# A change to a kernel

A Trainium2 kernel in raw Bass. Each change is traced through the code before it is run; then its result is given, and at the end why.

## The inputs

The reference program's inputs, by name, type and shape:

~~~text
L0_attn_x: float32 [4, 2048, 512]
L0_attn_norm_w: float32 [512]
L0_attn_in_proj_w: float32 [2320, 512]
L0_attn_conv_w: float32 [1280, 4]
L0_attn_conv_b: float32 [1280]
L0_attn_dt_bias: float32 [16]
L0_attn_A_log: float32 [16]
L0_attn_D: float32 [16]
L0_attn_gnorm_w: float32 [1024]
L0_attn_out_proj_w: float32 [512, 1024]
L0_ffn_w_router: float32 [512, 64]
L0_ffn_b_router: float32 [64]
L0_ffn_we_gate: float32 [64, 512, 256]
L0_ffn_we_up: float32 [64, 512, 256]
L0_ffn_we_down: float32 [64, 256, 512]
L0_ffn_ws_gate: float32 [512, 256]
L0_ffn_ws_up: float32 [512, 256]
L0_ffn_ws_down: float32 [256, 512]
L0_c: float32 [4, 512]
L0_wmod: float32 [512, 3072]
~~~

## The kernel

This version passes the check below. Parts that the changes do not touch are left out, as marked.

~~~python
import concourse.bass as bass
from concourse import mybir
from contextlib import ExitStack
FP32 = mybir.dt.float32
FP32R = mybir.dt.float32r
BF16 = mybir.dt.bfloat16
I32 = mybir.dt.int32
U32 = mybir.dt.uint32
ALU = mybir.AluOpType
ACT = mybir.ActivationFunctionType
AX = mybir.AxisListType
P = 128
BATCH, SEQ, DM = 4, 2048, 512
# ... lines 14 to 16 left out
KD = DM // P
DI = 1024
KI = DI // P
NH, HD = 16, 64
NE = 10
TAPS = 4
DIN = 2 * DI + 2 * P + NH
EXPERTS, TOPK, FF = 64, 8, 256
# ... lines 25 to 35 left out
ROW = DM + EXPERTS
KEY = 1 << 20
# ... lines 38 to 41 left out
NACC = 2
def wait_apart(eng, sem, value, passed):
    eng.wait_ge(sem, value)
    eng.sem_inc(passed, 1)
def at_least(eng, sem, value):
    if isinstance(value, int) and value <= 0:
        return
    eng.wait_ge(sem, value)
class Order:
    def __init__(self, eng, sem, per):
        self.eng, self.sem, self.per = eng, sem, per
    def begin(self, chunk):
        self.base, self.n = chunk * self.per, 0
    def mark(self, ins):
        ins.then_inc(self.sem, 1)
        self.n += 1
        return self.n
    def wait(self, n=None):
        self.eng.wait_ge(self.sem, self.base + (self.n if n is None else n))
    def wait_apart(self, passed):
        wait_apart(self.eng, self.sem, self.base + self.n, passed)
    def end(self):
        assert self.n == self.per, (self.n, self.per)
def program(nc, x, c_t, w_mod, w_in, conv_w, conv_b, dt_bias, a_log, d_skip, norm_w, gnorm_w,
# ... lines 66 to 73 left out
    with ExitStack() as top:
        sems = {}
        def sem(name):
            sems[name] = nc.alloc_semaphore(name=name)
            return sems[name]
        def tile(stack, name, shape, dt=FP32):
            return stack.enter_context(nc.sbuf_tensor(name, shape, dt))
        bank = [top.enter_context(nc.psum_tensor(f"bank{i}", [P, 1024], FP32)) for i in range(4)]
        def half(i):
            return bank[i // 2][:, (i % 2) * 512:(i % 2) * 512 + 512]
        ident = tile(top, "ident", [P, P])
        tri = tile(top, "tri", [P, P])
# ... lines 86 to 89 left out
        nbase = tile(top, "nbase", [P, EXPERTS])
        mixer(nc, top, sem, tile, bank, half, locals())
        passed = sems.pop("passed")
# ... lines 93 to 96 left out
        sems["passed"] = passed
        route_tables = tables(nc, top, sem, tile, bank, half, locals())
        ff = feed_forward(nc, top, tile)
        experts(nc, top, sem, tile, bank, half, locals(), route_tables, ff)
        combine(nc, top, sem, tile, bank, half, locals(), ff)
def mixer(nc, top, sem, tile, bank, half, env):
# ... lines 103 to 109 left out
    ident, tri, tri_strict, ones, iota_e, iota_p, nbase = (env[k] for k in (
        "ident", "tri", "tri_strict", "ones", "iota_e", "iota_p", "nbase"))
    with ExitStack() as ph:
        def sb(name, shape, dt=FP32):
            return tile(ph, name, shape, dt)
        mod = sb("mod", [P, 2, 5, DM])
        w_in = sb("w_in", [P, KD, DIN])
        w_out = sb("w_out", [P, KI, DM])
        conv_w = sb("conv_w", [P, NE, TAPS])
        conv_b = sb("conv_b", [P, NE])
        dt_bias = sb("dt_bias", [P, NH])
        a_neg = sb("a_neg", [P, NH])
        d_skip = sb("d_skip", [P, NH])
        norm_w = sb("norm_w", [P, KD])
        gnorm_w = sb("gnorm_w", [P, KI])
        w_router = sb("w_router", [P, KD, EXPERTS])
# ... lines 126 to 132 stand in the diff
        tri_bf = sb("tri_bf", [P, P], BF16)
        ones_bf = sb("ones_bf", [P, P], BF16)
        s_zero = sem("s_zero")
# ... lines 136 to 138 left out
        s_const = sem("s_const")
# ... lines 140 to 144 left out
        with ExitStack() as st:
# ... lines 146 to 161 left out
            with nc.Block() as block:
                @block.sync
                def _(sp):
# ... lines 165 to 172 left out
                    sp.dma_start(list_dram.rearrange("(p m j) a -> p m (j a)", p=P, m=LREP),
                                 pad_id[:].unsqueeze(1).to_broadcast([P, LREP, P])).then_inc(s_list, 16)
# ... lines 175 to 183 left out
                def _(pool):
                    nc.gpsimd.memset(ident[:], 0.0).then_inc(s_const, 1)
                    nc.gpsimd.memset(tri[:], 1.0).then_inc(s_const, 1)
                    nc.gpsimd.memset(tri_strict[:], 1.0).then_inc(s_const, 1)
                    nc.gpsimd.memset(ones[:], 1.0).then_inc(s_const, 1)
                    nc.gpsimd.memset(starts[:], 1.0).then_inc(s_const, 1)
                    nc.gpsimd.memset(ends[:], 1.0).then_inc(s_const, 1)
# ... lines 191 to 197 stand in the diff
                                            base=0, pattern=[[-1, P]], channel_multiplier=1).then_inc(s_const, 1)
                    nc.gpsimd.affine_select(out=tri[:], in_=tri[:], compare_op=ALU.is_ge, fill=0.0,
                                            base=0, pattern=[[1, P]], channel_multiplier=-1).then_inc(s_const, 1)
                    nc.gpsimd.affine_select(out=tri_strict[:], in_=tri_strict[:], compare_op=ALU.is_gt, fill=0.0,
                                            base=0, pattern=[[1, P]], channel_multiplier=-1).then_inc(s_const, 1)
                    nc.gpsimd.memset(starts[:].rearrange("p (b c) -> p b c", b=BATCH)[:, :, 0:1], 0.0).then_inc(s_const, 1)
                    nc.gpsimd.memset(ends[:].rearrange("p (b c) -> p b c", b=BATCH)[:, :, CPB - 1:CPB], 0.0).then_inc(s_const, 1)
# ... lines 205 to 218 left out
                    pool.wait_ge(s_const, 16)
                    nc.gpsimd.tensor_copy(tri_bf[:], tri_strict[:]).then_inc(s_const, 1)
                @block.scalar
                def _(act):
                    act.wait_ge(s_const, 8)
                    act.dma_start(h2_dram[TOKENS:TOKENS + P, :], zeros[:]).then_inc(s_zero, 16)
                    for dram in acc_dram:
                        act.dma_start(dram.rearrange("(p n) d -> p n d", p=P),
                                      zeros[:, 0:DM].unsqueeze(1).to_broadcast([P, TOKENS // P + 1, DM])).then_inc(s_zero, 16)
# ... lines 228 to 233 left out
                    for k in range(KD):
                        nc.scalar.activation(w_in[:, k, 0:DIN // 2], w_in[:, k, 0:DIN // 2], ACT.Copy,
                                             scale=norm_w[:, k:k + 1]).then_inc(s_act_set, 1)
                    for k in range(KI):
                        nc.scalar.activation(w_out[:, k, :], w_out[:, k, :], ACT.Copy,
                                             scale=gnorm_w[:, k:k + 1]).then_inc(s_act_set, 1)
# ... lines 240 to 250 left out
                def _(dve):
# ... lines 252 to 285 left out
                            dve.wait_ge(s_mod, n + 5)
                            nc.vector.tensor_tensor(row, mod_abs[:], mod_sign[:], ALU.mult).then_inc(s_mod, 1)
                            n += 6
# ... lines 289 to 294 stand in the diff
        st1 = sb("st1", [P, 6])
        mv1 = sb("mv1", [P, 2])
        ve1 = sb("ve1", [P, 1])
# ... lines 298 to 301 left out
        junk = sb("junk", [P, DI], mybir.dt.bfloat16)
        ssq = sb("ssq", [P, 1])
        rre = sb("rre", [P, 1])
# ... lines 305 to 314 stand in the diff
        sp_r = sb("sp_r", [P, NH])
        sp_s = sb("sp_s", [P, NH])
        sp_q = sb("sp_q", [P, NH])
        sp_p = sb("sp_p", [P, NH])
        sp_m = sb("sp_m", [P, NH])
        dt = sb("dt", [P, NH])
# ... lines 321 to 327 stand in the diff
        x1s = sb("x1s", [P, DI])
        x2s = sb("x2s", [P, DI])
        lm = sb("lm", [P, NH * P])
        tmp_s = sb("tmp_s", [P, DI])
        y = sb("y", [P, DI])
# ... lines 333 to 335 left out
        y_t = sb("y_t", [P, KI, P])
# ... lines 337 to 358 left out
        picked = sb("picked", [P, EXPERTS], BF16)
# ... lines 360 to 362 left out
        key = sb("key", [P, EXPERTS])
        kmax = sb("kmax", [P, 8])
        w_raw = sb("w_raw", [P, PARTS, WP])
        w_hi = sb("w_hi_m", [P, PARTS, WP], FP32R)
        pos = sb("pos", [P, 2, TOPK], I32)
        x_in = [sem("x_in0"), sem("x_in1")]
        x1_st = [sem("x1_st0"), sem("x1_st1")]
        h2_st = [sem("h2_st0"), sem("h2_st1")]
        list_st = [sem("list_st0"), sem("list_st1")]
        w_ld = [sem(f"w_ld{i}") for i in range(PARTS)]
# ... lines 373 to 379 stand in the diff
                 "hn2_done h2_half h2_done h2T_ps h2T_sb rt_ps rt_th sc_done picked_done rank_ps rank_done pos_done "
                 "dve_sp ln1_var ln1_rs ln2_var ln2_rs rr_var r2_var dve_e dve_f dve_b dve_t1 dve_t2 dve_l wd_done w_hi w_lo").split()
        S = {n: sem(n) for n in names}
# ... lines 383 to 387 left out
        def col(t, chunk):
            if isinstance(chunk, int):
                return t[:, chunk:chunk + 1]
            return t[:, bass.ds(chunk, 1)]
        def rows_of(dram, chunk):
# ... lines 393 to 398 stand in the diff
            return t.unsqueeze(2).to_broadcast([P, t.shape[1], w])
        def steps(eng, step, between={}):
            def one(s):
# ... lines 402 to 411 left out
        def split_hi(act, j, i):
            act.wait_ge(w_ld[i], 16 * (j + 1))
            nc.scalar.copy(w_hi[:, i, :], w_raw[:, i, :]).then_inc(S["w_hi"], 1)
        def split_lo(dve, j, i):
            dve.wait_ge(S["w_hi"], PARTS * j + i + 1)
            nc.vector.tensor_tensor(w_raw[:, i, :].bitcast(FP32R), w_raw[:, i, :],
                                    w_hi[:, i, :].bitcast(FP32), ALU.subtract).then_inc(S["w_lo"], 1)
# ... lines 419 to 426 left out
        with nc.Block() as block:
# ... lines 428 to 466 left out
            def _(pool):
# ... lines 468 to 529 left out
                for p in range(2):
                    pool.wait_ge(list_st[p], 16 * TOPK * NCH // 2)
            @block.scalar
            def _(act):
                def step(e, f, c, t, q, p, ws):
                    if ws is not None:
                        split_hi(act, ws, 0)
                    if c is not None:
                        act.wait_ge(S["dt_done"], c + 1)
# ... lines 539 to 544 left out
                        at_least(act, S["x1s_done"], c)
                        at_least(act, S["yadd_done"], c)
                        nc.scalar.copy(xt[:], bank[1][:]).then_inc(S["xt_sb"], 1)
                        act.wait_ge(S["small_sb"], c + 1)
                        at_least(act, S["yoff_sb"], c)
                        at_least(act, S["x2s_done"], c)
                        nc.scalar.activation(eacs[:], acs[:], ACT.Exp).then_inc(S["exps"], 1)
                        at_least(act, S["states_ps"], c)
# ... lines 553 to 599 stand in the diff
                        nc.scalar.activation(trt[:], half(4)[:, RT:RT + EXPERTS], ACT.Tanh, scale=0.5).then_inc(S["rt_th"], 1)
                    if e is not None:
# ... lines 602 to 604 left out
                    if f is not None:
                        act.wait_ge(S["dt_abs"], f + 1)
                        nc.scalar.activation(sp_u[:], sp_a[:], ACT.Exp, scale=-1.0).then_inc(S["dt_u"], 1)
# ... lines 608 to 635 stand in the diff
                def step(e, f, c, t, q, p, ws):
                    if c is not None:
                        pe.wait_ge(S["xbc_done"], c + 1)
                        at_least(pe, S["rank_done"], c - 1)
                        at_least(pe, S["yadd_done"], c)
                        for i in range(KI):
                            last = nc.tensor.transpose(bank[1][:, i * P:(i + 1) * P], xbc[:, p, i, :], ident[:])
                        last.then_inc(S["xtok_ps"], 1)
                        at_least(pe, S["yT_sb"], c)
                        pe.wait_ge(S["dt_done"], c + 1)
# ... lines 646 to 648 left out
                        nc.tensor.matmul(half(4)[:, 2 * P + NH:2 * P + 2 * NH], ones[:], dta[:], start=True, stop=True).then_inc(S["small_ps"], 1)
                        at_least(pe, S["x1_done"], c)
                        for j in range(2):
# ... lines 652 to 655 left out
                            for i in range(2):
                                at = j * DI + i * 512
                                last = nc.tensor.matmul(dst[:, i * 512:(i + 1) * 512], above[:], lm[:, at:at + 512], start=True, stop=True)
                            last.then_inc(S["rows_ps"], 1)
                    if f is not None:
                        pe.wait_ge(S["xr_done"], f + 1)
                        at_least(pe, S["gz_done"], 2 * f - 1)
                        for k in range(KD):
                            last = nc.tensor.transpose(half(0)[:, k * P:(k + 1) * P], xr[:, k * P:(k + 1) * P], ident[:])
# ... lines 665 to 681 stand in the diff
                        pe.wait_ge(S["h2_done"], t + 1)
                        pe.wait_ge(S["yT_sb"], t + 1)
                        for k in range(KD):
# ... lines 685 to 696 stand in the diff
                        pe.wait_ge(S["h2T_sb"], t + 1)
                        for k in range(KD):
                            last = nc.tensor.matmul(half(4)[:, RT:RT + EXPERTS], h2_t[:, k, :], w_router[:, k, :],
# ... lines 700 to 705 stand in the diff
                        for j in range(2):
# ... lines 707 to 725 stand in the diff
                        pe.wait_ge(S["y_done"], c + 1)
                        pe.wait_ge(S["state_done"], c + 1)
# ... lines 728 to 751 stand in the diff
                tt, ts, stt = nc.vector.tensor_tensor, nc.vector.tensor_scalar, nc.vector.scalar_tensor_tensor
                SERIES, SERIES_IN_ROUTE = 11, 9
                def softplus_series(f, n):
                    if f is None:
                        return
                    if n == 0:
                        dve.wait_ge(S["dt_u"], f + 1)
                        done = ts(sp_r[:], sp_u[:], 2.0, None, ALU.add)
                    else:
                        softplus.wait()
# ... lines 762 to 765 left out
                    elif n == 3:
                        done = tt(sp_q[:], sp_s[:], sp_s[:], ALU.mult)
                    elif n == 4:
                        done = ts(sp_p[:], sp_q[:], 1.0 / 15, 1.0 / 13, ALU.mult, ALU.add)
                    elif n == 5:
                        done = tt(sp_p[:], sp_p[:], sp_q[:], ALU.mult)
                    elif n > 5:
                        done = stt(out=sp_p[:], in0=sp_p[:], scalar=1.0 / (11, 9, 7, 5, 3)[n - 6], in1=sp_q[:],
# ... lines 774 to 779 stand in the diff
                        split_lo(dve, ws, 0)
# ... lines 781 to 787 stand in the diff
                        tt(acs[:, 2 * NH:3 * NH], acs[:, NH:2 * NH], acs[:, 0:NH], ALU.subtract).then_inc(S["small_sb"], 1)
                    if c is not None:
                        dve.wait_ge(S["xt_sb"], c + 1)
                        dve.wait_ge(S["dt_done"], c + 1)
                        at_least(dve, S["x2s_done"], c)
                        tt(heads(x1s[:]), heads(xt[:]), per_head(dt[:]), ALU.mult).then_inc(S["x1s_done"], 1)
# ... lines 794 to 808 stand in the diff
                        early.mark(nc.vector.bn_stats(st1[:], xin[:, p, :]))
                        at_least(dve, S["ln1_stat"], e)
                        early.wait_apart(passed)
                        early.mark(nc.vector.bn_aggr(mv1[:], st1[:]))
                        early.wait()
                        ts(ve1[:], mv1[:, 1:2], LN_EPS, None, ALU.add).then_inc(S["ln1_var"], 1)
                        early.end()
# ... lines 816 to 839 stand in the diff
                    if c is not None:
                        dve.wait_ge(S["yoff_ps"], c + 1)
                        at_least(dve, S["yT_ps"], c)
                        at_least(dve, S["ssq2_done"], c)
                        tt(heads(y[:]), heads(bank[3][:]), per_head(eacs[:, 0:NH]), ALU.mult).then_inc(S["yoff_sb"], 1)
                        dve.wait_ge(S["states_ps"], c + 1)
                        dve.wait_ge(S["tmps_done"], c + 1)
                        tt(state[:], tmp_s[:], bank[2][:], ALU.add).then_inc(S["state_done"], 1)
                    if c is not None:
                        dve.wait_ge(S["ydiag_ps"], c + 1)
                        dve.wait_ge(S["yoff_sb"], c + 1)
                        back.mark(tt(y[:], y[:], bank[1][:], ALU.add))
                        back.wait()
                        dve.wait_ge(S["xd_done"], c + 1)
# ... lines 854 to 860 stand in the diff
                        ts(sc[:], trt[:], 0.5, 0.5, ALU.mult, ALU.add).then_inc(S["sc_done"], 1)
                        dve.wait_ge(S["sc_done"], t + 1)
                        route.mark(tt(swb[:], sc[:], b_router[:], ALU.add))
                        series(0)
                        route.wait_apart(passed)
# ... lines 866 to 868 left out
                        route.wait()
                        route.mark(tt(gs[:], g8[:, :, 0], g8[:, :, 1], ALU.add))
                        series(1)
                        route.wait_apart(passed)
                        route.mark(nc.vector.max(out=gmax[:], in_=gs[:]))
                        series(2)
                        route.wait_apart(passed)
                        route.mark(nc.vector.max_index(out=gidx[:], in_max=gmax[:], in_values=gs[:]))
                        series(3)
                        route.wait()
                        route.mark(nc.vector.tensor_copy(gidf[:], gidx[:]))
                        series(4)
                        route.wait()
                        route.mark(tt(gcmp[:], iota_e[:, 0:GROUPS].unsqueeze(2).to_broadcast([P, GROUPS, TOPG]),
                                      gidf[:, 0:TOPG].unsqueeze(1).to_broadcast([P, GROUPS, TOPG]), ALU.is_equal))
                        route.wait()
                        route.mark(nc.vector.tensor_reduce(gmask[:], gcmp[:], AX.X, ALU.max))
                        series(5)
                        route.wait()
                        route.mark(tt(heads(ms[:], GROUPS, 8), heads(swb[:], GROUPS, 8), per_head(gmask[:], 8), ALU.mult))
                        route.wait_apart(passed)
# ... lines 890 to 898 left out
                        route.wait()
                        route.mark(nc.vector.tensor_reduce(wsum[:], wd[:], AX.X, ALU.add))
                        route.end()
                    if f is not None:
                        dve.wait_ge(S["conv_th"], f + 1)
                        stt(out=xbc[:, 1 - p, :, :].rearrange("p n t -> p (n t)"), in0=xbc[:, 1 - p, :, :].rearrange("p n t -> p (n t)"),
                            scalar=1.0, in1=acc[:].rearrange("p n t -> p (n t)"), op0=ALU.add, op1=ALU.mult).then_inc(S["xbc_done"], 1)
# ... lines 906 to 908 left out
                    if t is not None:
                        place.begin(t)
                        route.wait(13)
                        place.mark(ts(winv[:], wsum[:], 1e-20, None, ALU.add))
                        place.wait()
                        place.mark(nc.vector.reciprocal(winv[:], winv[:]))
                        place.wait()
                        at_least(dve, h2_st[1 - p], 16 * (t // 2))
                        ts(h2[:, 1 - p, DM:ROW], wd[:], winv[:], 0.5 * ROUTED_SCALE, ALU.mult, ALU.mult).then_inc(S["wd_done"], 1)
                    if f is not None:
                        softplus.wait()
                        softplus.end()
                        stt(out=sp_m[:], in0=sp_p[:], scalar=1.0, in1=sp_s[:], op0=ALU.add, op1=ALU.mult)
                        ts(sp_r[:], sp_x[:], 0.0, None, ALU.max).then_inc(S["dve_sp"], 1)
                        dve.wait_ge(S["dve_sp"], 2 * f + 1)
                        stt(out=dt[:], in0=sp_m[:], scalar=2.0, in1=sp_r[:], op0=ALU.mult, op1=ALU.add).then_inc(S["dve_sp"], 1)
                        dve.wait_ge(S["dve_sp"], 2 * f + 2)
                        at_least(dve, S["rows_ps"], 2 * f)
# ... lines 927 to 947 stand in the diff
                        dve.wait_ge(S["out_ps"], c + 1)
                        dve.wait_ge(S["xg_done"], c + 1)
# ... lines 950 to 952 left out
                        back.mark(stt(out=x1[:, p, :], in0=half(7), scalar=r2[:], in1=modrow(G_A, c), op0=ALU.mult, op1=ALU.mult))
                        back.wait()
                        tt(x1[:, p, :], x1[:, p, :], xg[:, p, :], ALU.add).then_inc(S["x1_done"], 1)
# ... lines 956 to 958 left out
                        back.wait_apart(passed)
                        back.mark(nc.vector.bn_aggr(mv2[:], st2[:]))
# ... lines 961 to 966 stand in the diff
    E = EXPERTS
    HB = NBLK // 2
# ... lines 969 to 971 left out
    with ExitStack() as st:
        def sb(name, shape, dt=FP32):
            return tile(st, name, shape, dt)
# ... lines 975 to 1001 left out
        with nc.Block() as block:
# ... lines 1003 to 1015 left out
            def _(dve):
                own = Order(dve, s_own, 0)
                own.begin(0)
                tt, ts = nc.vector.tensor_tensor, nc.vector.tensor_scalar
# ... lines 1020 to 1080 left out
        last = nc.tensor.matmul(acc, a, b, start=(i == 0), stop=(i == len(terms) - 1))
    return last
def feed_forward(nc, top, tile):
    def sb(name, shape, dt=FP32):
        return tile(top, name, shape, dt)
# ... lines 1086 to 1089 left out
WSLOTS = 3
def experts(nc, top, sem, tile, bank, half, env, tab, ff):
    ident, h2_dram, acc_dram = env["ident"], env["h2_dram"], env["acc_dram"]
    hi_dram, lo_dram = env["hi_dram"], env["lo_dram"]
    SLOTS, YSLOTS = 8, 4
    passed = env["sems"]["passed"]
# ... lines 1096 to 1099 left out
    with ExitStack() as st:
        def sb(name, shape, dt=FP32):
            return tile(st, name, shape, dt)
# ... lines 1103 to 1106 left out
        w_in = [sem(f"w_in{i}") for i in range(WSLOTS)]
# ... lines 1108 to 1110 left out
        S = {n: sem("e_" + n) for n in names}
# ... lines 1112 to 1128 left out
        with nc.Block() as block:
# ... lines 1130 to 1220 left out
            def _(act):
                def step(b, q):
# ... lines 1223 to 1238 left out
                    if valid(prev):
# ... lines 1240 to 1243 left out
                        nc.scalar.activation(y[:, r % YSLOTS, :], half(6 + r % 2), ACT.Copy,
                                             scale=xg_flat[:, bass.ds(e + (r * ROW + DM), 1)]).then_inc(S["y_sb"], 1)
# ... lines 1246 to 1274 left out
def combine(nc, top, sem, tile, bank, half, env, ff):
# ... lines 1276 to 1279 left out
    SLOTS = 4
    with ExitStack() as st:
        def sb(name, shape, dt=FP32):
            return tile(st, name, shape, dt)
# ... lines 1284 to 1286 left out
        acc = [sb(f"acc_c{i}", [P, SLOTS, DM]) for i in range(NACC)]
# ... lines 1288 to 1294 left out
        S = {n: sem("c_" + n) for n in names}
# ... lines 1296 to 1477 left out
~~~

## The check

Each version is built for the chip and then run in the instruction-level simulator with its race detector on. The run must end, and the outputs must be finite and agree with the reference within bounds. A version can fail by a data race, a semaphore race, a deadlock, NaN or inf, wrong values, a read of memory that it has not written, or a refusal by the build. The simulator fills memory that was never written with NaN and refuses most reads of bytes that still belong to an earlier tile. The race detector takes semaphore waits and drains, with what follows from them, as order. Queue order serves between TensorE's matmuls and transposes, except in the row-tile case below; on another engine it does not order a compute instruction's write after an earlier compute instruction's read, whatever the distance. It also counts as data races, when nothing orders them, two engines on one PSUM bank and 32-partition quadrant, reads included; two matmuls from different row tiles of one tiling mode into one bank and quadrant; and two Pool instructions in which different Q7 cores both read or both write the same 16 partitions, the cores being counted from each operand's start partition. A wait on an engine's compute instruction covers its earlier compute instructions. Most reads of SBUF or PSUM bytes last written under another tensor's name are refused, padding included.

## Change 1, to the kernel above

~~~diff
--- before.py
+++ after.py
@@ -126,7 +126,7 @@
         b_router = sb("b_router", [P, EXPERTS])
         starts = sb("starts", [P, NCH])
         ends = sb("ends", [P, NCH])
-        raw = sb("raw", [P, 2, NE, TAPS - 1 + P])
+        xn_t = sb("xn_t", [P, KD, TAPS - 1 + P])
         state = sb("state", [P, DI])
         tok_id = sb("tok_id", [P, 2], I32)
         zeros = sb("zeros", [P, ROW])
@@ -191,7 +191,7 @@
                     nc.gpsimd.memset(state[:], 0.0).then_inc(s_const, 1)
                     nc.gpsimd.memset(zeros[:], 0.0).then_inc(s_const, 1)
                     nc.gpsimd.memset(ones_bf[:], 1.0).then_inc(s_const, 1)
-                    nc.gpsimd.memset(raw[:], 0.0).then_inc(s_const, 1)
+                    nc.gpsimd.memset(xn_t[:], 0.0).then_inc(s_const, 1)
                     nc.gpsimd.memset(minus_half[:], -0.5).then_inc(s_const, 1)
                     pool.wait_ge(s_const, 11)
                     nc.gpsimd.affine_select(out=ident[:], in_=ident[:], compare_op=ALU.not_equal, fill=1.0,
@@ -289,6 +289,8 @@
                     dve.wait_ge(s_mod, n)
                     nc.vector.tensor_copy(mod_abs[:, 0:1], mod_row[:, 0, 0:1]).then_inc(s_setup, 1)
         RT = 3 * P
+        XGROUPS = 4
+        OLD = TAPS - 1
         passed = sem("passed")
         SH_A, SC_A, G_A, SH_B, SC_B = range(5)
         xin = sb("xin", [P, 2, DM])
@@ -305,10 +307,9 @@
         rr = sb("rr", [P, 1])
         xr = sb("xr", [P, DM])
         xg = sb("xg", [P, 2, DM])
-        xn_t = sb("xn_t", [P, KD, P])
         acc = sb("acc", [P, NE, P])
         xbc = sb("xbc", [P, 2, NE, P])
-        gz = sb("gz", [P, DI])
+        gz = sb("gz", [P, 2, DI])
         sp_x = sb("sp_x", [P, NH])
         sp_a = sb("sp_a", [P, NH])
         sp_u = sb("sp_u", [P, NH])
@@ -321,7 +322,6 @@
         dta = sb("dta", [P, NH])
         xt = sb("xt", [P, DI])
         btok = sb("btok", [P, P])
-        gm = sb("gm", [P, P])
         acs = sb("acs", [P, 3 * NH])
         eacs = sb("eacs", [P, 3 * NH])
         etk = sb("etk", [P, NH])
@@ -373,7 +373,7 @@
         w_st = [sem(f"w_st{i}") for i in range(PARTS)]
         s_mod2 = sem("s_mod2")
         names = ("ln1_stat hn_done h_half h_done ssq_done rr_done xr_done xg_half xg_done "
-                 "xnT_ps xnT_sb xbc_ps raw_sb carry tap0 conv_done conv_th xbc_done dt_raw dt_abs dt_u dt_done "
+                 "xnT_ps xnT_sb xbc_ps carry tap0 taps conv_th xbc_done dt_raw dt_abs dt_u dt_done "
                  "z_ps z_th gz_done xtok_ps xt_sb small_ps small_sb exps btok_sb etk_done rows_ps l_in "
                  "l_exp m_done x1s_done x2s_done tmps_done xd_done yoff_ps yoff_sb states_ps state_done "
                  "ydiag_ps yadd_done y_done ssq2_done r2_done yT_ps yT_sb out_ps x1_done ln2_stat "
@@ -393,6 +393,10 @@
             if isinstance(chunk, int):
                 return dram[chunk * P:(chunk + 1) * P, :]
             return dram[bass.ds(chunk * P, P), :]
+        def group(g):
+            return range(3 * g, min(3 * g + 3, NE))
+        def raw_of(i):
+            return half((1, 0, 6, 7)[i // 3])[:, i % 3 * (OLD + P):(i % 3 + 1) * (OLD + P)]
         def heads(t, n=NH, w=HD):
             return t.rearrange("p (h w) -> p h w", h=n)
         def per_head(t, w=HD):
@@ -553,47 +557,38 @@
                         nc.scalar.activation(btok[:], half(4)[:, P:2 * P], ACT.Copy, scale=col(ends, c)).then_inc(S["btok_sb"], 1)
                     if f is not None:
                         act.wait_ge(S["xnT_ps"], f + 1)
-                        at_least(act, S["z_ps"], 2 * f)
-                        nc.scalar.copy(xn_t[:].rearrange("p k t -> p (k t)"), half(0)).then_inc(S["xnT_sb"], 1)
+                        act.wait_ge(S["carry"], f + 1)
+                        nc.scalar.copy(xn_t[:, :, OLD:], half(0).rearrange("p (k t) -> p k t", k=KD)).then_inc(S["xnT_sb"], 1)
+                    if c is not None:
+                        for j in range(2):
+                            act.wait_ge(S["rows_ps"], 2 * c + j + 1)
+                            nc.scalar.activation(lm[:, j * DI:(j + 1) * DI], (bank[3] if j == 0 else bank[1])[:], ACT.Exp).then_inc(S["l_exp"], 1)
                     if t is not None:
                         act.wait_ge(S["ln2_stat"], t + 1)
                         at_least(act, S["h2_done"], t)
                         nc.scalar.activation(hn2[:], x1[:, 1 - p, :], ACT.Identity, bias=nm2[:], scale=rs2[:]).then_inc(S["hn2_done"], 1)
-                    if c is not None:
-                        for j in range(2):
-                            act.wait_ge(S["rows_ps"], 2 * c + j + 1)
-                            nc.scalar.activation(lm[:, j * DI:(j + 1) * DI], (bank[3] if j == 0 else bank[1])[:], ACT.Exp).then_inc(S["l_exp"], 1)
-                    def projections(g):
-                        act.wait_ge(S["xbc_ps"], 3 * f + g + 1)
-                        n = (4, 4, 2)[g]
-                        nc.scalar.copy(raw[:, 1 - p, 4 * g:4 * g + n, TAPS - 1:],
-                                       half(1 - g % 2)[:, 0:n * P].rearrange("p (n t) -> p n t", n=n)).then_inc(S["raw_sb"], 1)
                     def first_tap(g):
-                        act.wait_ge(S["raw_sb"], 3 * f + g + 1)
+                        act.wait_ge(S["xbc_ps"], XGROUPS * f + g + 1)
                         at_least(act, S["xbc_done"], f)
-                        for i in range(4 * g, min(4 * g + 4, NE)):
-                            last = nc.scalar.activation(acc[:, i, :], raw[:, 1 - p, i, 0:P], ACT.Identity,
+                        for i in group(g):
+                            last = nc.scalar.activation(acc[:, i, :], raw_of(i)[:, 0:P], ACT.Identity,
                                                         bias=conv_b[:, i:i + 1], scale=conv_w[:, i, 0:1])
                         last.then_inc(S["tap0"], 1)
                     if f is not None:
-                        act.wait_ge(S["carry"], f + 1)
-                        projections(0)
                         first_tap(0)
-                    if f is not None:
-                        projections(1)
                         first_tap(1)
                     if e is not None:
                         act.wait_ge(S["ln1_stat"], e + 1)
                         at_least(act, S["h_done"], e)
                         nc.scalar.activation(hn[:], xin[:, p, :], ACT.Identity, bias=nm1[:], scale=rs1[:]).then_inc(S["hn_done"], 1)
                     if f is not None:
-                        projections(2)
+                        first_tap(2)
                     if t is not None:
                         act.wait_ge(S["h2T_ps"], t + 1)
                         at_least(act, S["rt_ps"], t)
                         nc.scalar.copy(h2_t[:].rearrange("p k t -> p (k t)"), half(5)).then_inc(S["h2T_sb"], 1)
                     if f is not None:
-                        first_tap(2)
+                        first_tap(3)
                     if t is not None:
                         act.wait_ge(S["rt_ps"], t + 1)
                         at_least(act, S["sc_done"], t)
@@ -608,28 +603,28 @@
                     if ws is not None:
                         split_hi(act, ws, 1)
                     if f is not None:
-                        act.wait_ge(S["conv_done"], f + 1)
+                        act.wait_ge(S["taps"], XGROUPS * (f + 1))
                         at_least(act, S["yoff_ps"], f - 1)
                         nc.scalar.activation(xbc[:, 1 - p, :, :], acc[:], ACT.Tanh).then_inc(S["conv_th"], 1)
                     if e is not None:
                         act.wait_ge(S["rr_done"], e + 1)
                         at_least(act, S["xnT_ps"], e)
                         nc.scalar.activation(xr[:], h[:], ACT.Copy, scale=rr[:]).then_inc(S["xr_done"], 1)
+                    if f is not None:
+                        act.wait_ge(S["z_ps"], 2 * f + 1)
+                        at_least(act, S["y_done"], f - 1)
+                        nc.scalar.activation(gz[:, 1 - p, 0:512], half(0), ACT.Tanh, scale=0.5).then_inc(S["z_th"], 1)
+                    if f is not None:
+                        act.wait_ge(S["z_ps"], 2 * f + 2)
+                        nc.scalar.activation(gz[:, 1 - p, 512:1024], half(1), ACT.Tanh, scale=0.5).then_inc(S["z_th"], 1)
+                    if c is not None:
+                        act.wait_ge(S["yT_ps"], c + 1)
+                        at_least(act, S["out_ps"], c)
+                        nc.scalar.copy(y_t[:].rearrange("p k t -> p (k t)"), bank[2][:]).then_inc(S["yT_sb"], 1)
                     if c is not None:
                         act.wait_ge(S["y_done"], c + 1)
                         at_least(act, S["r2_done"], c)
                         nc.scalar.activation(junk[:], y[:], ACT.Square, accum_out=ssq2[:]).then_inc(S["ssq2_done"], 1)
-                    if f is not None:
-                        act.wait_ge(S["z_ps"], 2 * f + 1)
-                        at_least(act, S["y_done"], f)
-                        nc.scalar.activation(gz[:, 0:512], half(0), ACT.Tanh, scale=0.5).then_inc(S["z_th"], 1)
-                    if f is not None:
-                        act.wait_ge(S["z_ps"], 2 * f + 2)
-                        nc.scalar.activation(gz[:, 512:1024], half(1), ACT.Tanh, scale=0.5).then_inc(S["z_th"], 1)
-                    if c is not None:
-                        act.wait_ge(S["yT_ps"], c + 1)
-                        at_least(act, S["out_ps"], c)
-                        nc.scalar.copy(y_t[:].rearrange("p k t -> p (k t)"), bank[2][:]).then_inc(S["yT_sb"], 1)
                 steps(act, step)
             @block.tensor
             def _(pe):
@@ -665,17 +660,17 @@
                         last.then_inc(S["xnT_ps"], 1)
                         pe.wait_ge(S["xnT_sb"], f + 1)
                         at_least(pe, S["gz_done"], 2 * f)
-                        for g in range(3):
-                            if g == 2:
-                                pe.wait_ge(S["raw_sb"], 3 * f + 1)
-                            for i in range((4, 4, 2)[g]):
-                                m = DI + (4 * g + i) * P
+                        for g in range(XGROUPS):
+                            if g == 2 and c is not None:
+                                pe.wait_ge(S["l_exp"], 2 * c + 1)
+                            for i in group(g):
+                                m = DI + i * P
                                 for k in range(KD):
-                                    last = nc.tensor.matmul(half(1 - g % 2)[:, i * P:(i + 1) * P], w_in[:, k, m:m + P],
+                                    last = nc.tensor.matmul(raw_of(i), w_in[:, k, m:m + P],
                                                             xn_t[:, k, :], start=(k == 0), stop=(k == KD - 1))
-                            if g == 2:
+                            if g == XGROUPS - 1:
                                 for k in range(KD):
-                                    last = nc.tensor.matmul(half(1)[:, 2 * P:2 * P + NH], xn_t[:, k, :],
+                                    last = nc.tensor.matmul(half(7)[:, 2 * P:2 * P + NH], xn_t[:, k, OLD:],
                                                             w_in[:, k, DIN - NH:DIN], start=(k == 0), stop=(k == KD - 1))
                             last.then_inc(S["xbc_ps"], 1)
                     if t is not None:
@@ -685,12 +680,6 @@
                             last = nc.tensor.transpose(half(5)[:, k * P:(k + 1) * P], h2[:, 1 - p, k * P:(k + 1) * P], ident[:])
                         last.then_inc(S["h2T_ps"], 1)
                     if c is not None:
-                        pe.wait_ge(S["l_exp"], 2 * c + 1)
-                        at_least(pe, S["state_done"], c)
-                        for j in range(2):
-                            last = nc.tensor.matmul(bank[3][:, j * 512:(j + 1) * 512], xbc[:, p, 9, :],
-                                                    state[:, j * 512:(j + 1) * 512], start=True, stop=True)
-                        last.then_inc(S["yoff_ps"], 1)
                         pe.wait_ge(S["btok_sb"], c + 1)
                         pe.wait_ge(S["small_sb"], c + 1)
                     if t is not None:
@@ -700,6 +689,13 @@
                                                     start=(k == 0), stop=(k == KD - 1))
                         last.then_inc(S["rt_ps"], 1)
                     if c is not None:
+                        pe.wait_ge(S["x1s_done"], c + 1)
+                        pe.wait_ge(S["m_done"], 2 * c + 2)
+                        for hh in range(NH):
+                            last = nc.tensor.matmul(bank[1][:, hh * HD:(hh + 1) * HD], lm[:, hh * P:(hh + 1) * P],
+                                                    x1s[:, hh * HD:(hh + 1) * HD], start=True, stop=True)
+                        last.then_inc(S["ydiag_ps"], 1)
+                    if c is not None:
                         if t is not None:
                             pe.wait_ge(S["rt_th"], t + 1)
                         pe.wait_ge(S["x2s_done"], c + 1)
@@ -707,19 +703,22 @@
                             last = nc.tensor.matmul(bank[2][:, j * 512:(j + 1) * 512], btok[:],
                                                     x2s[:, j * 512:(j + 1) * 512], start=True, stop=True)
                         last.then_inc(S["states_ps"], 1)
-                        pe.wait_ge(S["x1s_done"], c + 1)
-                        pe.wait_ge(S["m_done"], 2 * c + 2)
-                        for hh in range(NH):
-                            last = nc.tensor.matmul(bank[1][:, hh * HD:(hh + 1) * HD], lm[:, hh * P:(hh + 1) * P],
-                                                    x1s[:, hh * HD:(hh + 1) * HD], start=True, stop=True)
-                        last.then_inc(S["ydiag_ps"], 1)
+                    if c is not None:
+                        if f is None:
+                            pe.wait_ge(S["l_exp"], 2 * c + 1)
+                        else:
+                            pe.wait_ge(S["taps"], XGROUPS * (f + 1))
+                            pe.wait_ge(S["dt_raw"], f + 1)
+                        at_least(pe, S["state_done"], c)
+                        for j in range(2):
+                            last = nc.tensor.matmul(bank[3][:, j * 512:(j + 1) * 512], xbc[:, p, 9, :],
+                                                    state[:, j * 512:(j + 1) * 512], start=True, stop=True)
+                        last.then_inc(S["yoff_ps"], 1)
                     if f is not None:
                         for j in range(2):
-                            pe.wait_ge(S["raw_sb"], 3 * f + 2 + j)
-                            if j == 1:
-                                pe.wait_ge(S["dt_raw"], f + 1)
+                            pe.wait_ge(S["taps"], XGROUPS * f + 2 - j)
                             for k in range(KD):
-                                last = nc.tensor.matmul(half(j), xn_t[:, k, :], w_in[:, k, j * 512:(j + 1) * 512],
+                                last = nc.tensor.matmul(half(j), xn_t[:, k, OLD:], w_in[:, k, j * 512:(j + 1) * 512],
                                                         start=(k == 0), stop=(k == KD - 1))
                             last.then_inc(S["z_ps"], 1)
                     if c is not None:
@@ -728,24 +727,24 @@
                         for i in range(KI):
                             last = nc.tensor.transpose(bank[2][:, i * P:(i + 1) * P], y[:, i * P:(i + 1) * P], ident[:])
                         last.then_inc(S["yT_ps"], 1)
+                    if c is not None:
+                        pe.wait_ge(S["yT_sb"], c + 1)
+                        pe.wait_ge(S["yoff_sb"], c + 1)
+                        for i in range(KI):
+                            last = nc.tensor.matmul(half(7), y_t[:, i, :], w_out[:, i, :], start=(i == 0), stop=(i == KI - 1))
+                        last.then_inc(S["out_ps"], 1)
                     if t is not None:
                         pe.wait_ge(S["picked_done"], t + 1)
                         if c is not None:
                             pe.wait_ge(S["yadd_done"], c + 1)
                         nc.tensor.matmul(half(2)[:, 0:EXPERTS], tri_bf[:], picked[:], start=True, stop=True)
                         nc.tensor.matmul(half(2)[:, EXPERTS:2 * EXPERTS], ones_bf[:], picked[:], start=True, stop=True).then_inc(S["rank_ps"], 1)
-                    if c is not None:
-                        pe.wait_ge(S["yT_sb"], c + 1)
-                        pe.wait_ge(S["yoff_sb"], c + 1)
-                        for i in range(KI):
-                            last = nc.tensor.matmul(half(7), y_t[:, i, :], w_out[:, i, :], start=(i == 0), stop=(i == KI - 1))
-                        last.then_inc(S["out_ps"], 1)
                 steps(pe, step)
             @block.vector
             def _(dve):
                 early = Order(dve, S["dve_e"], 2)
                 softplus = Order(dve, S["dve_f"], 11)
-                conv = Order(dve, S["dve_l"], 4 * (TAPS - 1) - 1)
+                conv = Order(dve, S["dve_l"], 4 * (TAPS - 2))
                 back = Order(dve, S["dve_b"], 5)
                 route = Order(dve, S["dve_t1"], 13)
                 place = Order(dve, S["dve_t2"], 5)
@@ -774,6 +773,9 @@
                                    op0=ALU.add, op1=ALU.mult)
                     softplus.mark(done)
                 def step(e, f, c, t, q, p, ws):
+                    if f is not None:
+                        at_least(dve, S["z_ps"], 2 * f)
+                        ts(xn_t[:, :, 0:OLD], xn_t[:, :, P:P + OLD], col(starts, f), None, ALU.mult).then_inc(S["carry"], 1)
                     def series(n):
                         softplus_series(f, n)
                     if ws is not None:
@@ -781,7 +783,7 @@
                     if c is not None:
                         back.begin(c)
                         dve.wait_ge(S["small_ps"], c + 1)
-                        tt(gm[:], half(4)[:, 0:P], tri[:], ALU.mult)
+                        tt(half(4)[:, 0:P], half(4)[:, 0:P], tri[:], ALU.mult)
                         at_least(dve, S["exps"], c)
                         back.mark(nc.vector.tensor_copy(acs[:, 0:2 * NH], half(4)[:, 2 * P:2 * P + 2 * NH]))
                         back.wait()
@@ -794,15 +796,11 @@
                         dve.wait_ge(S["exps"], c + 1)
                         at_least(dve, S["tmps_done"], c)
                         ts(etk[:], eacs[:, NH:2 * NH], col(ends, c), None, ALU.mult).then_inc(S["etk_done"], 1)
-                    if f is not None:
-                        at_least(dve, S["raw_sb"], 3 * f)
-                        ts(raw[:, 1 - p, :, 0:TAPS - 1], raw[:, p, :, P:P + TAPS - 1], col(starts, f), None,
-                           ALU.mult).then_inc(S["carry"], 1)
                     if c is not None:
                         for j in range(2):
                             dve.wait_ge(S["l_exp"], 2 * c + j + 1)
                             tt(heads(lm[:, j * DI:(j + 1) * DI], 8, P), heads(lm[:, j * DI:(j + 1) * DI], 8, P),
-                               gm[:].unsqueeze(1).to_broadcast([P, 8, P]), ALU.mult).then_inc(S["m_done"], 1)
+                               half(4)[:, 0:P].unsqueeze(1).to_broadcast([P, 8, P]), ALU.mult).then_inc(S["m_done"], 1)
                     if e is not None:
                         early.begin(e)
                         dve.wait_ge(x_in[p], 16 * (e // 2 + 1))
@@ -816,24 +814,23 @@
                     if f is not None:
                         conv.begin(f)
                         for g in range(2):
-                            dve.wait_ge(S["raw_sb"], 3 * f + (1, 3)[g])
-                            dve.wait_ge(S["tap0"], 3 * f + (1, 3)[g])
-                            cuts = ((0, 2, 4), (4, 7, NE))[g]
                             for k in range(1, TAPS):
                                 for hf in range(2):
-                                    if k > 1:
-                                        conv.wait(2 * (TAPS - 1) * g + 2 * (k - 2) + hf + 1)
-                                    for i in range(cuts[hf], cuts[hf + 1]):
-                                        last = stt(out=acc[:, i, :], in0=raw[:, 1 - p, i, k:k + P], scalar=conv_w[:, i, k:k + 1],
+                                    if k == 1:
+                                        dve.wait_ge(S["tap0"], XGROUPS * f + 2 * g + hf + 1)
+                                    else:
+                                        conv.wait(2 * (TAPS - 2) * g + 2 * (k - 2) + hf + 1)
+                                    for i in group(2 * g + hf):
+                                        last = stt(out=acc[:, i, :], in0=raw_of(i)[:, k:k + P], scalar=conv_w[:, i, k:k + 1],
                                                    in1=acc[:, i, :], op0=ALU.mult, op1=ALU.add)
-                                    if (g, k, hf) == (1, TAPS - 1, 1):
-                                        last.then_inc(S["conv_done"], 1)
+                                    if k == TAPS - 1:
+                                        last.then_inc(S["taps"], 1)
                                     else:
                                         conv.mark(last)
                             if g == 0:
                                 softplus.begin(f)
-                                dve.wait_ge(S["raw_sb"], 3 * f + 3)
-                                tt(sp_x[:], half(1)[:, 2 * P:2 * P + NH], dt_bias[:], ALU.add).then_inc(S["dt_raw"], 1)
+                                dve.wait_ge(S["xbc_ps"], XGROUPS * (f + 1))
+                                tt(sp_x[:], half(7)[:, 2 * P:2 * P + NH], dt_bias[:], ALU.add).then_inc(S["dt_raw"], 1)
                                 dve.wait_ge(S["dt_raw"], f + 1)
                                 stt(out=sp_a[:], in0=sp_x[:], scalar=-1.0, in1=sp_x[:], op0=ALU.mult, op1=ALU.max).then_inc(S["dt_abs"], 1)
                         conv.end()
@@ -854,7 +851,7 @@
                         tt(y[:], y[:], xt[:], ALU.add).then_inc(S["yadd_done"], 1)
                         dve.wait_ge(S["yadd_done"], c + 1)
                         dve.wait_ge(S["gz_done"], 2 * c + 2)
-                        tt(y[:], y[:], gz[:], ALU.mult).then_inc(S["y_done"], 1)
+                        tt(y[:], y[:], gz[:, p, :], ALU.mult).then_inc(S["y_done"], 1)
                     if t is not None:
                         route.begin(t)
                         dve.wait_ge(S["rt_th"], t + 1)
@@ -927,21 +924,8 @@
                         tt(dta[:], dt[:], a_neg[:], ALU.mult).then_inc(S["dt_done"], 1)
                         for j in range(2):
                             dve.wait_ge(S["z_th"], 2 * f + j + 1)
-                            stt(out=gz[:, j * 512:(j + 1) * 512], in0=gz[:, j * 512:(j + 1) * 512], scalar=1.0,
+                            stt(out=gz[:, 1 - p, j * 512:(j + 1) * 512], in0=gz[:, 1 - p, j * 512:(j + 1) * 512], scalar=1.0,
                                 in1=half(j), op0=ALU.add, op1=ALU.mult).then_inc(S["gz_done"], 1)
-                    if t is not None:
-                        dve.wait_ge(S["rank_ps"], t + 1)
-                        place.mark(stt(out=key[:], in0=half(2)[:, 0:EXPERTS], scalar=-1.0, in1=nbase[:], op0=ALU.mult, op1=ALU.add))
-                        tt(nbase[:], nbase[:], half(2)[:, EXPERTS:2 * EXPERTS], ALU.subtract).then_inc(S["rank_done"], 1)
-                        at_least(dve, list_st[1 - p], 16 * TOPK * (t // 2))
-                        ts(tok_id[:, 1 - p:2 - p], tok_id[:, 1 - p:2 - p], 2.0 * P, None, ALU.add)
-                        place.wait()
-                        place.mark(tt(key[:], key[:], picked[:], ALU.mult))
-                        place.wait_apart(passed)
-                        place.mark(nc.vector.max(out=kmax[:], in_=key[:]))
-                        place.wait()
-                        place.end()
-                        ts(pos[:, 1 - p, :], kmax[:], -1.0, float(KEY), ALU.mult, ALU.add).then_inc(S["pos_done"], 1)
                     if ws is not None:
                         split_lo(dve, ws, 1)
                     if c is not None:
@@ -961,6 +945,19 @@
                         back.wait()
                         back.end()
                         ts(ve2[:], mv2[:, 1:2], LN_EPS, None, ALU.add).then_inc(S["ln2_var"], 1)
+                    if t is not None:
+                        dve.wait_ge(S["rank_ps"], t + 1)
+                        place.mark(stt(out=key[:], in0=half(2)[:, 0:EXPERTS], scalar=-1.0, in1=nbase[:], op0=ALU.mult, op1=ALU.add))
+                        tt(nbase[:], nbase[:], half(2)[:, EXPERTS:2 * EXPERTS], ALU.subtract).then_inc(S["rank_done"], 1)
+                        at_least(dve, list_st[1 - p], 16 * TOPK * (t // 2))
+                        ts(tok_id[:, 1 - p:2 - p], tok_id[:, 1 - p:2 - p], 2.0 * P, None, ALU.add)
+                        place.wait()
+                        place.mark(tt(key[:], key[:], picked[:], ALU.mult))
+                        place.wait_apart(passed)
+                        place.mark(nc.vector.max(out=kmax[:], in_=key[:]))
+                        place.wait()
+                        place.end()
+                        ts(pos[:, 1 - p, :], kmax[:], -1.0, float(KEY), ALU.mult, ALU.add).then_inc(S["pos_done"], 1)
                 steps(dve, step)
 def tables(nc, top, sem, tile, bank, half, env):
     ident, tri, ones, nbase, list_dram = (env[k] for k in ("ident", "tri", "ones", "nbase", "list_dram"))
~~~

### Trace

1. Hunks in order.
- `raw` is replaced by `xn_t` [P, 4, 131]; the Pool memset follows, `s_const` count unchanged.
- `XGROUPS = 4`, `OLD = 3`; `gz` doubled to two slots; `gm` removed.
- Semaphores `raw_sb`, `conv_done` removed, `taps` added.
- `group(g)`: 0-2, 3-5, 6-8, 9. `raw_of(i)`: halves 1, 0, 6, 7, width 131.
- ACT: `xn_t` copy waits `carry`; first taps read PSUM; Tanh waits `taps`; `gz` slot `1 - p`; `ssq2` moved last.
- PE: projections into `raw_of`, dt projection into `half(7)`; ydiag earlier, yoff later; out before rank.
- DVE: `conv` per 8; carry on `xn_t` at the top; mask multiplied in place in `half(4)`; taps read PSUM; rank block moved last.

2. Banks. `half(0)`, `half(1)` are bank[0]; `half(2)`, `half(3)` bank[1]; `half(4)`, `half(5)` bank[2]; `half(6)`, `half(7)` bank[3]. Each half is 512 fp32, one 2 KiB bank. Three slices take 393 columns, under 512. Group 3 takes `half(7)[:, 0:131]`, dt takes 256:272. Groups of `start` open one after another, each closed before the next, so cleared bits hit only finished data. `gz` grows 4 KiB while `raw` (10480 bytes) and `gm` leave: space shrinks.

3. Counts. `conv.mark` fires for k=1,2, two hf, two g: 8 = `4 * (TAPS - 2)`. Waits for g=0,k=2: marks 1, 2; k=3: marks 3, 4; g=1: 5, 6, 7, 8. Each names the preceding tap of the same group. `taps` rises in group order 0,1,2,3, four per chunk; `tap0` and `xbc_ps` also four. Consistent.

4. `xn_t`. Step relation: y of chunk c uses `gz_done` 2c+2 and slot p, written with slot `1 - p` a step earlier, so f = c+1; `x1[:, 1 - p]` gives t = c-1. Carry for f waits `z_ps >= 2f`, which covers all PE reads of chunk f-1; those waited `xnT_sb`, covering the ACT write. ACT writes `xn_t[:, :, OLD:]` after `carry >= f+1`, which brings `z_ps` with it. PE waits `xnT_sb`. For f=0 the carry reads columns 128:131 from the setup memset under the name `xn_t`. Values: projection without bias is linear, so carried inputs times `starts` give the old carried projections. Closed.

5. Do projections overwrite live banks? Group 0 into `half(1)`: `gz_done >= 2f` covers the last DVE read, which waited `z_th`. Group 1 into `half(0)`: `xnT_sb` covers the ACT copy. Groups 2, 3 into bank[3]: `l_exp >= 2c+1` covers the Exp read of the whole of bank[3]. The earlier `x1` read of `half(7)` is covered by `at_least(pe, S["x1_done"], c)`. In the first step with c None, bank[3] is unused before.

6. ACT and DVE on the same half. The Trainium skill, page "PSUM — Partial Sum Buffer", states that two engines on one bank and quadrant collide, reads included. DVE taps of group g wait `tap0` for g, incremented on the last ACT read of that half. The dt read of `half(7)` waits only `xbc_ps >= 4(f+1)`; ACT `first_tap(3)` reads `half(7)[:, 0:128]` after the same `xbc_ps` value. At that point DVE has waited `tap0` up to `4f + 2` only (g=0, hf=0,1). So DVE `tt(sp_x[:], half(7)[:, 256:272], ...)` and ACT `activation(acc[:, 9, :], raw_of(9)[:, 0:P])` touch the same bank, all quadrants. Is there an order?

7. ACT to DVE: the read sits in `if g == 0`, before the waits `tap0 >= 4f+3`, `4f+4`. Waits earlier in the DVE step: `small_ps`, `xt_sb`, `exps`, `l_exp`, `x_in`, `tap0` 4f+1, 4f+2, `xbc_ps`. All of the ACT ones precede `first_tap(2)` in ACT order; `xbc_ps` comes from PE, which before it waited `xnT_sb` and `l_exp` only, both earlier than `first_tap(3)`. No order this way.

8. DVE to ACT: from `first_tap(0)` to `first_tap(3)` ACT waits `xbc_ps`, `xbc_done >= f`, `ln1_stat`, `h_done`, `h2T_ps`, `rt_ps >= t`. `h2T_ps` follows `h2_done >= t+1` on PE; no printed DVE line increments `h2_done`, `h_done` or `ln1_stat` after `dt_raw`, and their producers are left out (`ln1_var` precedes the conv block). `dt_abs` is waited by ACT only after `first_tap(3)`. In the first step, f=0, t is None, so the `h2T_ps` route is absent altogether. The passing version closed the same pair with `dve.wait_ge(S["raw_sb"], 3 * f + 3)`, an ACT semaphore after its read of `half(1)`; the replacement is a PE semaphore. The pair is unordered in every chunk, f=0 first: a PSUM bank conflict of two readers.

9. Remaining places. `half(4)` in place: DVE writes columns 0:128 after `small_ps`; ACT reads `half(4)[:, P:2 * P]` for `btok` after `small_sb`, so after it. New DVE reads of `half(4)` in the `m_done` multiplies wait `l_exp >= 2c+j+1`, whose Exp follows `btok` on ACT: covered. PE's router matmul into `half(4)[:, RT:]` waits `btok_sb`, `small_sb`, `h2T_sb`. Is it after the `m_done` reads? `h2T_sb` follows `first_tap(2)` on ACT, which waits no DVE event after `m_done`; `pe.wait_ge(S["m_done"], 2 * c + 2)` comes only after the router matmul. A chain through `ln1_stat` (ACT waits e+1 before the `h2_t` copy; `ln1_var` follows the multiplies on DVE) closes it when e is not None, if the left-out producer waits on `ln1_var`. In tail steps with e None a second conflict is possible, later than step 8.

10. yoff into bank[3] waits `taps >= 4(f+1)` and `dt_raw`, covering DVE and, through `tap0`, ACT. z into `half(0)` waits 4f+2 (group 1), `half(1)` 4f+1 (group 0): matched. out into `half(7)` waits `yoff_sb`. `gz` slot write waits `y_done >= f-1`, the read of chunk f-2 in that slot. States into bank[2] follow `m_done` in PE order.

11. Deadlock check. DVE yoff read needs PE yoff, which needs `taps`, earlier on DVE. PE z follows yoff; DVE `gz_done` waits `z_th`; ACT `z_th` precedes `yT_sb`, which needs `y_done`, issued on DVE before the `gz` step. Rank needs `picked_done`, `yadd_done`, both earlier on DVE; rank block last. `pe` waits `rank_done >= c-1`, the previous step. No cycle found. Each DVE op has one PSUM tensor input at most (`tt(half(4), half(4), tri)` has one).

12. Weighing. The conflict of steps 6 to 8 on `half(7)` arises in the first f step and depends on no schedule, since no wait links the two reads; the router conflict of step 9 is possible and later. Forecast: the race detector reports a data race on the PSUM bank.

Verdict before the run: it fails with a data race (chance of passing: 7 in 100).

### Result

The version failed with a data race.

~~~text
PsumBankConflict: PSUM bank conflict (core 0): Activation READ(bank3) and the earlier DVE READ(bank3) both use PSUM bank 7, partitions 0-31, and nothing orders them: the earlier instruction is DVE instruction #53 and engine Activation is only synchronized with DVE instructions through #34.
Prior Instruction I-21631 : DVE TensorTensor wait:S[xbc_ps]>=4 out=[dt.float32@sp_x_set:[[16, 128], [1, 16]]] in=[dt.float32@bank3_set+768:[[1024, 128], [1, 16]], dt.float32@dt_bias_set:[[16, 128], [1, 16]]] op=AluOpType.add  update:S[dt_raw]++1
Current Instruction I-6089 : ACT Activation wait:S[xbc_ps]>=4 out=[dt.float32@acc_set+1152:[[1280, 128], [1, 128]]] in=[dt.float32@bank3_set+512:[[1024, 128], [1, 128]], dt.float32@conv_b_set+9:[[10, 128], [1, 1]], dt.float32@conv_w_set+36:[[40, 128], [1, 1]], 0] func=ActivationFunctionType.Identity  update:S[tap0]++1
~~~

## Trying a fix

Steps 6 to 8 found this fault. Activation's READ is `first_tap(3)`, `bank3_set+512`; the earlier DVE READ, #53, is the dt add at `bank3_set+768`. Both wait `xbc_ps` 4; Activation is synchronized only through DVE #34. A repair needs `tap0` before the dt read. Step 9's router write also needs `m_done`.

~~~diff
--- before.py
+++ after.py
@@ -682,4 +682,5 @@
                     if c is not None:
                         pe.wait_ge(S["btok_sb"], c + 1)
+                        pe.wait_ge(S["m_done"], 2 * c + 2)
                         pe.wait_ge(S["small_sb"], c + 1)
                     if t is not None:
@@ -830,5 +831,5 @@
                             if g == 0:
                                 softplus.begin(f)
-                                dve.wait_ge(S["xbc_ps"], XGROUPS * (f + 1))
+                                dve.wait_ge(S["tap0"], XGROUPS * (f + 1))
                                 tt(sp_x[:], half(7)[:, 2 * P:2 * P + NH], dt_bias[:], ALU.add).then_inc(S["dt_raw"], 1)
                                 dve.wait_ge(S["dt_raw"], f + 1)
~~~

The fourth `tap0` increment follows ACT's read of `half(7)` and carries `xbc_ps`, so the dt read gains both orders. ACT reaches it without `dt_raw` or `dt_abs` as far as printed. The router matmul now follows the mask reads of `half(4)`, which wait for `l_exp`, not for the router. No count or space changes. The main risks are a left-out Pool wait that closes a cycle and a fault hidden by the first. Chance of passing: 80 in 100.

The patched version passed the check.

The run confirms that the pair in the message is ordered now and that the whole version passes; it was not run on a chip. The `tap0` wait cures the fault and keeps the change. It gives up an overlap: the dt read and the taps of group 2 now also wait for ACT's `h2_t` copy, where there is one. The try's "needs" is too strict: an ACT wait on `dt_raw` before `first_tap(3)` would also order the pair, the other way round. The added `m_done` wait orders the router matmul after the mask reads of `half(4)`; whether the kernel needed it rests on left-out lines, and no run tested that hunk alone.

## Why change 1 failed

The rule comes from the Trainium skill, page "PSUM — Partial Sum Buffer": two engines may not use one bank and quadrant at once, reads against reads and disjoint columns included. In the passing kernel the dt read of `half(1)` stood behind `dve.wait_ge(S["raw_sb"], 3 * f + 3)`, raised by ACT's last projection copy out of that half. A chip could be harmed where the two reads coincide: the same page reports an error status and wrong data for colliding readers.

The trace in hindsight. The forecast was right. Steps 6 to 8 decided it and named the pair in the message.

Two wordings in step 7 are false. Its list of the DVE waits earlier in the step is not complete: it omits, among others, `z_ps`, `ln1_stat` and the `w_hi` wait in `split_lo`. None of these gives the order: `z_ps` and `ln1_stat` are waited for at counts from the step before, and ACT raises the `w_hi` count at the top of its step. Step 7 also says that PE before `xbc_ps` "waited `xnT_sb` and `l_exp` only", while the f block also has PE wait for `xr_done` and `gz_done`; both come from the step before, so the conclusion of step 7 stands. On recount 393, 10480 bytes, 8 marks and the `taps` values all hold.

Steps 8 and 9 rested on left-out producers of `ln1_stat`, `h_done` and `h2_done`; the message settles step 8 for f = 0, since no such chain ordered the pair there; its "in every chunk" is not settled. The router conflict of step 9 was shown by no run: the first one stopped earlier, and the patched version waits for `m_done` before the router matmul.

To carry over. When an ACT copy out of PSUM is removed and ACT and DVE both read the bank directly, check that waits order each pair of their reads that share a bank and quadrant. Either engine may go first, but the later one must wait on something that follows the earlier one's read. A PE semaphore that both wait for gives no such order, and disjoint columns do not separate them.
